# A change to a kernel

A Trainium2 kernel in raw Bass. Each change is traced through the code before it is run; then its result is given, and at the end why.

## The inputs

From the reference program:

~~~python
kernel_name = 'mk_gnn_ffn_d2_gnn_r16_5e4a3f'
~~~

The reference program's inputs, by name, type and shape:

~~~text
x: float32 [3125, 256]
src: int32 [53125]
dst: int32 [53125]
L0_gnn_Wl0: float32 [256, 512]
L0_gnn_bl0: float32 [512]
L0_gnn_Wr0: float32 [256, 512]
L0_gnn_gamma0: float32 [512]
L0_gnn_beta0: float32 [512]
L0_gnn_Wl1: float32 [512, 512]
L0_gnn_bl1: float32 [512]
L0_gnn_Wr1: float32 [512, 512]
L0_gnn_gamma1: float32 [512]
L0_gnn_beta1: float32 [512]
L0_gnn_Wl2: float32 [512, 256]
L0_gnn_bl2: float32 [256]
L0_gnn_Wr2: float32 [512, 256]
L0_gnn_gamma2: float32 [256]
L0_gnn_beta2: float32 [256]
L0_ffn_W_fx: float32 [256, 512]
L0_ffn_b_fx: float32 [512]
L0_ffn_W_x: float32 [256, 512]
L0_ffn_b_x: float32 [512]
L0_ffn_W_slice: float32 [64, 64]
L0_ffn_b_slice: float32 [64]
L0_ffn_W_q: float32 [64, 64]
L0_ffn_W_k: float32 [64, 64]
L0_ffn_W_v: float32 [64, 64]
L0_ffn_W_out: float32 [512, 256]
L0_ffn_b_out: float32 [256]
L0_ffn_temperature: float32 [1, 8, 1, 1]
L1_gnn_W1: float32 [256, 256]
L1_gnn_b1: float32 [256]
L1_gnn_W2: float32 [256, 256]
L1_gnn_b2: float32 [256]
L1_gnn_a: float32 [1]
L1_ffn_Wr: float32 [256, 8]
L1_ffn_br: float32 [8]
L1_ffn_ln_g: float32 [8, 256]
L1_ffn_ln_b: float32 [8, 256]
L1_ffn_W1: float32 [8, 256, 1024]
L1_ffn_b1: float32 [8, 1024]
L1_ffn_W2: float32 [8, 1024, 256]
L1_ffn_b2: float32 [8, 256]
~~~

## The kernel

This version passes the check below. Parts that the changes do not touch are left out, as marked.

~~~python
import concourse.bass as bass
from concourse import mybir
from contextlib import ExitStack, contextmanager
P = 128
N = 3125
EDGES = 53125
F = 256
HID = 512
T = -(-N // P)
TAIL = N - (T - 1) * P
BT = 5
NB = T // BT
BC = BT * P
TURNS = 3
XT = -(-TURNS * BT * BC // (2 * 256))
HB = BC // 2
LAST = N - (NB - 1) * BC - HB
NR = NB + 1
EC = -(-EDGES // P)
GQ = 8
GE = GQ * P
NG = EC // GQ
# ... lines 23 to 25 left out
LOOK = 4
# ... lines 27 to 32 left out
ASIZE = NB * P * AROW
# ... lines 34 to 56 left out
class Order:
    def __init__(self, eng, sem):
        self.eng, self.sem, self.base, self.n, self.turn, self.per = eng, sem, 0, 0, None, 0
    def mark(self, ins):
        ins.then_inc(self.sem, 1)
        self.n += 1
    def settle(self):
        if self.turn is None:
            self.eng.wait_ge(self.sem, self.base + self.n)
        else:
            self.eng.wait_ge(self.sem, self.turn * self.per + (self.base + self.n))
# ... lines 68 to 83 left out
def build(nc, x, src, dst, w, out):
    ctx = ExitStack()
    with ctx:
        def sb(name, shape, dt=fp32):
            return ctx.enter_context(nc.sbuf_tensor(name, shape, dt))
        def sem(name):
            return ctx.enter_context(nc.semaphore(name))
        def dram(name, shape, dt):
            return nc.dram_tensor(name, shape, dt, kind="Internal").ap()
        def runs(ap, **k):
            return ap.rearrange("p (a b) -> p a b", **k)
        at_flat = dram("at_counts", (ASIZE + GE * SPREAD, 1), fp16)
        odd_flat = dram("odd_counts", (ASIZE + GE * SPREAD, 1), fp16)
        ad_flat = dram("ad_counts", (ASIZE, 1), fp16)
        at = at_flat[0:ASIZE, :].rearrange("(b p r) a -> p b (r a)", b=NB, p=P)
        odd = odd_flat[0:ASIZE, :].rearrange("(b p r) a -> p b (r a)", b=NB, p=P)
        ad = ad_flat.rearrange("(b p r) a -> p b (r a)", b=NB, p=P)
        key_rows = dram("key_rows", (EC * P,), fp32)
# ... lines 102 to 138 left out
        def halves(d):
            return (runs(h16[:, 0:T * d], a=T), runs(h16[:, T * d:2 * T * d], a=T))
# ... lines 141 to 145 left out
        turned_rows16 = xrows[:, :, :].rearrange("p t c -> p (t c)").bitcast(fp16)
        odd_chunk = [turned_rows16[:, k * BT * BC:(k + 1) * BT * BC] for k in range(2)]
        turned = [runs(turned_rows16[:, s * BT * BC:(s + 1) * BT * BC], a=BT) for s in range(TURNS)]
# ... lines 149 to 159 left out
        eweight = ring[:, 832:832 + 2 * GE - P]
        weight_ps = ps[:, 4:8, :].rearrange("p k c -> p (k c)")[:, 0:2 * GE - P]
        krow = ring[:, 2752:2752 + LOOK * GE].rearrange("p (a c) -> p a c", a=LOOK)
        ejunk = [late[:, q * GE // 2:(q + 1) * GE // 2].bitcast(fp16) for q in range(6)] + [
            ring[:, 6848 + q * GE // 2:6848 + (q + 1) * GE // 2].bitcast(fp16) for q in range(GQ - 6)]
# ... lines 165 to 183 left out
        stage_rows = runs(harena[:, 6432:6432 + T * F], a=T)
# ... lines 185 to 206 left out
        zrows, negrows = (runs(harena[:, T * (F + 2) // 2 + k * BT * F:T * (F + 2) // 2 + (k + 1) * BT * F], a=BT) for k in range(2))
        urows = runs(harena[:, 0:BT * F], a=BT)
        conv_halves = []
        for k in range(2):
            c0 = k * T * (2 * F + 2)
            conv_halves.append((runs(h16[:, c0:c0 + T * (F + 2)], a=T), runs(h16[:, c0 + T * (F + 2):c0 + T * (2 * F + 2)], a=T)))
# ... lines 213 to 219 left out
        zrows_of = {3: zrows, 1: runs(tarena[:, T * F:T * F + BT * F], a=BT)}
        negrows_of = {3: negrows, 1: runs(tarena[:, T * F + BT * F:T * F + 2 * BT * F], a=BT)}
        wroute = late[:, 600:600 + 2 * EXPERTS].rearrange("p (d e) -> p d e", d=2)
        broute = late[0:1, 616:616 + EXPERTS]
        evec_in = late[0:96, 640:640 + P]
        evec = late[:, 768:768 + 96]
        xn = runs(tarena[:, T * F:2 * T * F], a=T)
        hot_lane = runs(tarena[:, 0:2 * T * P], a=2 * T)
        hot_column = harena[:, 0:2 * T * 2 * SC].rearrange("p (j v c) -> p j v c", j=2 * T, v=2)
        w1e = [ring[:, s * 4096:s * 4096 + 2048].rearrange("p (d h) -> p d h", d=2) for s in range(2)]
        w2e = [ring[:, s * 4096 + 2048:(s + 1) * 4096].rearrange("p (k o) -> p k o", k=EK) for s in range(2)]
        hT = [harena[:, s * 2048:(s + 1) * 2048].rearrange("p (k n) -> p k n", k=EK) for s in range(2)]
        xin = [runs(harena[:, 4096 + s * CT * F:4096 + (s + 1) * CT * F], a=CT) for s in range(2)]
        xeT = [runs(harena[:, 5120 + s * 2 * CAP:5120 + (s + 1) * 2 * CAP], a=2) for s in range(2)]
        yrow = [runs(harena[:, 6170 + s * CT * F:6170 + (s + 1) * CT * F], a=CT) for s in range(2)]
        b2e = [harena[:, 7200 + s * F:7200 + (s + 1) * F] for s in range(2)]
        evc = [harena[:, 7712 + s * EV:7712 + (s + 1) * EV] for s in range(2)]
        ids = harena[0:1, 7760:7760 + CHUNKS].bitcast(i32)
        lgt = late[:, 1540:1540 + T * EXPERTS].rearrange("p (t e) -> p t e", t=T)
        pri, count, place, seg_start = (
            harena[:, 8000 + k * T * EXPERTS:8000 + (k + 1) * T * EXPERTS].rearrange("p (t e) -> p t e", t=T) for k in range(4))
        sel1, sel2, picked = (late[:, 1740 + k * T * EXPERTS:1740 + (k + 1) * T * EXPERTS].rearrange("p (t e) -> p t e", t=T) for k in range(3))
        top1, top2 = (late[:, 2340 + k * T:2340 + (k + 1) * T] for k in range(2))
        gates = late[:, 2390:2390 + 2 * T].rearrange("p (k t) -> p k t", k=2)
        rank = late[:, 2440:2440 + EXPERTS]
        pri_b = late[:, 2450:2450 + BT * EXPERTS].rearrange("p (t e) -> p t e", t=BT)
        first_b = late[:, 2490:2490 + BT]
        gate1, gate2 = gates[:, 0, :], gates[:, 1, :]
        slot_at = harena[:, 9760:9760 + 2 * T].rearrange("p (k t) -> p k t", k=2)
        slot_i, column_i = (harena[:, 9810 + k * 2 * T:9810 + (k + 1) * 2 * T].bitcast(i32) for k in range(2))
        slot_column = harena[:, 10360:10360 + 2 * T]
        slot_lane = harena[:, 10410:10410 + 2 * T]
        past = harena[:, 9920:9921]
        slot_node, slot_gate = (harena[:, 10464 + k * SC:10464 + (k + 1) * SC] for k in range(2))
        slot_pad = harena[:, 10464 + 2 * SC:10464 + 3 * SC]
        from_row, to_row = (harena[:, 10464 + k * SC:10464 + (k + 1) * SC].bitcast(i32) for k in (3, 4))
        const_i = harena[:, 10784:10784 + P].bitcast(i32)
        node_i = harena[:, 10912:10912 + T].bitcast(i32)
        trash_i = harena[:, 10944:10944 + SC].bitcast(i32)
        unit_i = late[:, 2500:2516].bitcast(i32).rearrange("p (k e) -> p k e", k=2)
        unit_n, unit_end, unit_start, unit_seg = (late[:, 2516 + k * 16:2532 + k * 16] for k in range(4))
        pair_end, pair_start = unit_end[:, 0:EXPERTS], unit_start[:, 0:EXPERTS]
        single_end, single_start = unit_end[:, EXPERTS:2 * EXPERTS], unit_start[:, EXPERTS:2 * EXPERTS]
        pair_limit, pair_base, single_shift, spilled = (late[:, 2580 + k * EXPERTS:2580 + (k + 1) * EXPERTS] for k in range(4))
        spill = late[:, 2612:2613]
        single_no_i = harena[0:1, 9928:9928 + SINGLES].bitcast(i32)
        single_no, single_past, single_half, single_far = (harena[0:1, 9936 + k * SINGLES:9936 + (k + 1) * SINGLES] for k in range(4))
        chunk_no_i = harena[0:1, 9968:9968 + CHUNKS].bitcast(i32)
        chunk_no, chunk_of = harena[0:1, 10000:10000 + CHUNKS], harena[0:1, 10032:10032 + CHUNKS]
        passed = harena[0:1, 10064:10064 + CHUNKS * EXPERTS].rearrange("p (c e) -> p c e", c=CHUNKS)
        of_single = passed.rearrange("p (g j) e -> p g j e", j=TURN)[:, :, TURN - 1, :]
        past_single = late[0:1, 2620:2620 + SINGLES * EXPERTS].rearrange("p (c e) -> p c e", c=SINGLES)
        consts_ready, filled, edges_in, x_in, zero_ready, zeroed = map(sem, (
# ... lines 273 to 279 stand in the diff
        chunk_used = [sem(f"chunk_used{q}") for q in range(NB)]
        w0_in, wr1_in, wl1_in, w2_in = map(sem, ("first_weights_in", "wr1_in", "wl1_in", "w2_in"))
        dve_order, pool_order = sem("dve_order"), sem("pool_order")
        ln_var, ln_std, bn_done = map(sem, ("ln_var", "ln_std", "bn_done"))
        sc_col, sc_row, sc_pow, sc_all, sc_ready = map(sem, ("scale_columns", "scale_across", "scale_power", "scale_spread", "scale_ready"))
        ad_turned = [sem(f"ad_turned{s}") for s in range(TURNS)]
        ad_out = [sem(f"ad_stored{s}") for s in range(TURNS)]
        def fresh(tag, *names):
            return [sem(f"{tag}_{n}") for n in names]
        ent = [fresh(f"in{l}", "rows", "hi", "lo", "tps", "tcopied", "rps", "rdone") for l in range(3)] + [fresh("in3", "rows", "lo", "tps")]
        agg = [fresh(f"agg{l}", "mean", "ops", "odone") for l in range(3)]
        deg, degdone = fresh("agg0", "deg", "degdone")
        first_summed, half_summed = sem("first_features_summed"), sem("first_half_of_last_block_summed")
        late_w = sem("late_weights_in")
        f_rows, f_tps, f_tcp, f_lg, f_sub, f_exp, f_sw, f_used, f_swc = fresh(
            "ffn", "rows", "transposed", "copied", "logits", "shifted", "exps", "weights", "weights_used", "weightsT_copied")
        f_pe, f_dve, f_act, f_bias, f_sum, f_rps, f_x = fresh("ffn", "pe", "dve", "act", "bias_added", "weights_summed", "out_rows", "x")
        conv = fresh("conv_entry", "rows", "transposed", "copied", "products", "hi", "lo")
        c_bank, c_ones, c_square, c_norm, c_sum, c_deg, c_hi, c_read, c_h, c_x = fresh(
            "conv", "bank_summed", "ones", "squares", "norms", "squares_summed", "degrees", "hi", "sums_read", "hidden", "x")
        r_rows, r_tps, r_tcp, r_lg, r_lgc = fresh("route", "rows", "transposed", "copied", "logits", "logits_copied")
        r_dve, r_pe, r_act, r_const, r_hot = fresh("route", "dve", "pe", "act", "numbers", "one_hots")
        e_xn, xn_stored, r_rank = fresh("expert", "rows", "rows_stored", "ranks")
        row_in = [sem(f"chunk_rows_in{s}") for s in range(2)]
        e_in = [sem(f"chunk_vectors_in{s}") for s in range(2)]
        w1_in = [sem(f"expert_W1_in{s}") for s in range(2)]
        w2e_in = [sem(f"expert_W2_in{s}") for s in range(2)]
        e_tps, e_xe, e_hps, e_gelu, e_yps, e_b, e_y = fresh("expert", "transposed", "inputs", "hidden", "gelus", "outputs", "biased", "rows_out")
        moe_stored, y_added, y_used, out_stored = fresh("moe", "stored", "rows_added", "rows_used", "out_stored")
        block = ctx.enter_context(nc.Block())
        def nodes(b):
# ... lines 311 to 318 stand in the diff
            return ap.rearrange("p (h c) -> p h c", h=2)
        def three_stages(blocks, first, second, third, third_early=False):
            def turn(t, i):
                first(t, i)
                if third_early and (not isinstance(t, int) or t >= 2):
                    third(t - 2, (i - 2) % BT)
                if not isinstance(t, int) or t >= 1:
                    second(t - 1, (i - 1) % BT)
                if not third_early and (not isinstance(t, int) or t >= 2):
                    third(t - 2, (i - 2) % BT)
            for t in range(BT):
                turn(t, t)
            with blocks as b:
                for i in range(BT):
                    turn(b * BT + i, i)
            if third_early:
                third(T - 2, BT - 2)
            second(T - 1, BT - 1)
            if not third_early:
                third(T - 2, BT - 2)
            third(T - 1, BT - 1)
        def nothing(t, i):
            pass
        def before(i):
            return 2 if i >= 1 else 1
        def turn_out(k, i):
            return ps[:, i % 2, 0:F] if k == 0 else ps[:, 5, 0:F]
        def product_out(k, i):
            return ps[:, 2 + i % 2, 0:F] if k == 0 else ps[:, 6 + i % 2, 0:F]
        DIMS = [(2, 4), (4, 4), (4, 2)]
        PASSES = [1, 2, 1]
        FIRST = [0, NB, 3 * NB, 4 * NB]
        @block.sync
        def _(sp):
            sp.wait_ge(filled, 2)
            cut = (ER - 1) * RW
            for a, e in ((0, src), (1, dst)):
                for p0, p1 in ((0, 96), (96, ER - 1)):
                    sp.dma_start(eint[p0:p1, a, :], e[p0 * RW:p1 * RW].rearrange("(p c) -> p c", c=RW)).then_inc(edges_in, 16)
                sp.dma_start(eint[ER - 1:ER, a, 0:EDGES - cut], e[cut:EDGES].rearrange("(p c) -> p c", p=1)).then_inc(edges_in, 16)
            sp.dma_start(wx_in, w["L0_ffn_W_x"].rearrange("(d p) f -> p d f", p=P)).then_inc(fold_in, 16)
            sp.dma_start(wsl, w["L0_ffn_W_slice"]).then_inc(fold_in, 16)
            sp.dma_start(bxT, w["L0_ffn_b_x"].rearrange("(h c) -> c h", c=DH), allow_slow_non_contiguous=True).then_inc(fold_in, 16)
            sp.dma_start(temp_row, w["L0_ffn_temperature"].rearrange("a h b c -> a (h b c)")).then_inc(fold_in, 16)
            sp.dma_start(bsl_row, w["L0_ffn_b_slice"].rearrange("(a g) -> a g", a=1)).then_inc(fold_in, 16)
            sp.wait_ge(keys_dve, 1)
# ... lines 365 to 377 stand in the diff
                for q in range(NB):
                    sp.wait_ge(chunk_used[q], done)
                    sp.dma_start(chunk_flat[q], table[:, bass.ds(b, 1), q * BT * BC:(q + 1) * BT * BC].rearrange("p o e -> p (o e)")).then_inc(chunk_in[q], 16)
            def released(k, b):
                landed = sp.value_load(release[:, k, b:b + 1], min_val=GROUP, max_val=NG * GROUP)
                sp.nop(nofuse=True)
                sp.wait_ge((even_added, odd_added)[k], landed)
                sp.nop(nofuse=True)
            def load_even(n):
                b, q = n // NB, n % NB
                sp.wait_ge(chunk_used[q], b + 1)
                if n >= NB:
                    sp.wait_ge(sum_out[(n - NB) % 2], 16 * ((n - NB) // 2 + 1))
                sp.dma_start(chunk_flat[q], at[:, b, q * BT * BC:(q + 1) * BT * BC]).then_inc(chunk_in[q], 16)
            def load_odd(n):
                b, q = n // NB, n % NB
                if n >= 2:
                    sp.wait_ge(tables_summed, n - 1)
                sp.dma_start(odd_chunk[n % 2], odd[:, b, q * BT * BC:(q + 1) * BT * BC]).then_inc(odd_in[n % 2], 16)
            for b in range(NB - 1):
                released(0, b)
                released(1, b)
                for q in range(NB):
                    load_even(b * NB + q)
                    load_odd(b * NB + q)
            def half_of(table, q, h):
                return runs(table[:, NB - 1, q * BT * BC:(q + 1) * BT * BC], a=BT)[:, :, h * HB:(h + 1) * HB]
            def load_half_even(q, h):
                n = (NB - 1) * NB + q
                if h == 0:
                    sp.wait_ge(chunk_used[q], NB)
                    sp.wait_ge(sum_out[(n - NB) % 2], 16 * ((n - NB) // 2 + 1))
# ... lines 410 to 417 stand in the diff
                    load_half_even(q, h)
                released(1, NB - 1 + h)
                for q in range(NB):
                    load_half_odd(q, h)
            for k in range(2):
                sp.wait_ge(sum_out[k], 16 * len(range(k, NB * NB, 2)))
            for l in range(1, 3):
                with sp.Fori(0, NB) as b:
                    for k in range(PASSES[l]):
                        load_chunks(at, b, b * PASSES[l] + (FIRST[l] + k + 1))
            for s in range(TURNS):
                sp.wait_ge(ad_out[s], 16 * len(range(s, NB * NB, TURNS)))
            sp.dma_start(xrows[:, 0:XT, :], x[0:XT * P, :].rearrange("(t p) d -> p t d", p=P)).then_inc(x_in, 16)
            for c in range(4):
                with sp.Fori(0, NB) as b:
                    load_chunks(at if c % 2 == 0 else ad, b, b + (FIRST[3] + c * NB + 1))
            for q in range(NB):
                sp.wait_ge(chunk_used[q], FIRST[3] + 4 * NB + 1)
            sp.wait_ge(r_act, 2)
            for k0, k1, c0 in ((0, EK, 0), (EK, EK + 2, 64), (EK + 2, EV, 80)):
                sp.dma_start(evec_rows[:, :, k0:k1].rearrange("e p k -> p e k"),
                             evec[:, c0:c0 + EXPERTS * (k1 - k0)].rearrange("p (e k) -> p e k", e=EXPERTS), allow_slow_non_contiguous=True).then_inc(moe_stored, 16)
            sp.wait_ge(moe_stored, 16 * 3)
            sp.wait_ge(c_x, NB)
            sp.dma_start(x_sum[0:T * P, :].rearrange("(t p) d -> p t d", p=P), xrows[:, :, :]).then_inc(moe_stored, 16)
            sp.dma_start(x_sum[T * P:, :].rearrange("(t p) d -> p t d", p=P), xrows[:, 0:TR // P, :]).then_inc(moe_stored, 16)
            sp.wait_ge(r_dve, 2)
            def load_rows(c, s):
                e = bass.ds(sp.value_load(ids[:, bass.ds(c, 1)], min_val=0, max_val=EXPERTS - 1), 1)
                sp.dma_start(w1e[s], w["L1_ffn_W1"][e, :, :].rearrange("e (d p) h -> p (e d) h", p=P)).then_inc(w1_in[s], 16)
                sp.dma_start(evc[s], evec_rows[e, :, :].rearrange("e p k -> p (e k)")).then_inc(e_in[s], 16)
                return e
            def load_second(e, s):
                sp.dma_start(w2e[s], w["L1_ffn_W2"][e, :, :].rearrange("e (k p) o -> p (e k) o", p=P)).then_inc(w2e_in[s], 16)
                sp.dma_start(b2e[s], w["L1_ffn_b2"][e, :].rearrange("e o -> (e o)").partition_broadcast(P)).then_inc(w2e_in[s], 16)
            for s in range(2):
                load_second(load_rows(s, s), s)
            with sp.Fori(1, CHUNKS // 2) as g:
                for s in range(2):
                    sp.wait_ge(e_gelu, g * (2 * EK) + (s * EK - EK + 1))
                    sp.nop(nofuse=True)
                    e = load_rows(g * 2 + s, s)
                    sp.wait_ge(e_y, g * 2 + (s + 1))
                    sp.nop(nofuse=True)
                    load_second(e, s)
            sp.wait_ge(y_used, CHUNKS + 2)
            for b in range(0, NB, 2):
                r = slice(b * BC, min((b + 1) * BC, N))
                sp.dma_start(out[r, :], x_sum[r, :]).then_inc(out_stored, 16)
            sp.wait_ge(out_stored, 16 * NB)
        @block.gpsimd
        def _(pool):
# ... lines 470 to 478 left out
            o.mark(nc.gpsimd.memset(eweight, float(GE + 1)))
# ... lines 480 to 495 left out
            o.mark(nc.gpsimd.affine_select(out=eweight, in_=eweight, compare_op=ALU.is_gt, fill=1.0, base=GE - P,
                                           pattern=[[-1, 2 * GE - P]], channel_multiplier=1))
            o.settle()
            nc.gpsimd.tensor_copy(ident16[:, :], ident[:, :]).then_inc(consts_ready, 1)
            def add_group(g, table, added):
# ... lines 501 to 503 left out
                for c in range(g * GQ, (g + 1) * GQ):
                    nc.gpsimd.indirect_dma_start(
                        out=table, out_offset=bass.IndirectOffsetOnAxis(ap=eidx[:, c:c + 1], axis=0),
# ... lines 507 to 512 left out
            for g in range(0, NG, 2):
# ... lines 514 to 531 left out
            pool.dma_start(bout, w["L0_ffn_b_out"].partition_broadcast(P)).then_inc(late_w, 16)
            for k in range(2):
                pool.dma_start(wconv[k], w[f"L1_gnn_W{k + 1}"].rearrange("(d p) f -> p d f", p=P)).then_inc(late_w, 16)
                pool.dma_start(bconv[k], w[f"L1_gnn_b{k + 1}"].partition_broadcast(P)).then_inc(late_w, 16)
            pool.dma_start(slope, w["L1_gnn_a"].partition_broadcast(P)).then_inc(late_w, 16)
# ... lines 537 to 543 left out
            with pool.Fori(0, NB) as b:
                for i in range(BT):
                    r = bass.ds(b * BT + i, 1)
# ... lines 547 to 557 left out
            def gather_rows(c):
                for i in range(UNITS_OF[c]):
                    j = UNIT_AT[c] + i
                    nc.gpsimd.indirect_dma_start(out=xin[c % 2][:, i, :], out_offset=None, in_=xn_rows,
                                                 in_offset=bass.IndirectOffsetOnAxis(ap=from_row[:, j:j + 1], axis=0)).then_inc(row_in[c % 2], 16)
# ... lines 563 to 576 left out
            for c in range(CHUNKS):
                pool.wait_ge(e_y, c + 3)
                for i in range(UNITS_OF[c]):
                    j = UNIT_AT[c] + i
                    nc.gpsimd.indirect_dma_start(out=x_sum, out_offset=bass.IndirectOffsetOnAxis(ap=to_row[:, j:j + 1], axis=0),
# ... lines 582 to 588 left out
        def _(act):
# ... lines 590 to 600 left out
            for flat in (at_flat, odd_flat):
                act.dma_start(flat[ASIZE:ASIZE + GE * SPREAD, :].rearrange("(p n) a -> p (n a)", p=P), zeros16[:, 0:GE * SPREAD // P]).then_inc(zeroed, 16)
            clear(at, 0)
            clear(odd, 0)
# ... lines 605 to 609 left out
            for b in range(1, NB):
                act.wait_ge(zeroed, 32 * (b + 1))
                clear(at, b)
                clear(odd, b)
# ... lines 614 to 625 left out
            def half_nodes(b, h):
                return bass.ds(b * BC + h * HB, HB)
# ... lines 628 to 634 left out
            def half_done(l, b, h, c=HB):
                nfo = DIMS[l][1]
                rps, rdone = ent[l][5:7]
                for fo in range(nfo):
                    n = h * nfo + fo
                    wait(rps, b * (2 * nfo) + (n + 2))
                    nc.scalar.activation(tfeat[:, fo, bass.ds(b * BC + h * HB, c)], ps[:, 4 + n % 4, 0:c],
# ... lines 642 to 648 left out
            with act.Fori(0, NB) as b:
                for i in range(BT):
                    wait(rows, b * BT + (i + 1))
                    nc.scalar.activation(hh[:, bass.ds(b * BT + i, 1), :], urow[:, i:i + 1, :], ACT.Copy, scale=LN_SCALE).then_inc(hi, 1)
# ... lines 653 to 657 left out
            for n in range(NB * NB):
                b, q = n // NB, n % NB
                wait(tables_summed, n + 1 if b < NB - 1 else n + NB + 1)
# ... lines 661 to 682 left out
            for l in (1, 2):
# ... lines 684 to 688 left out
                def high_rows(b, tiles):
                    for i in tiles:
                        wait(tps, b * BT + (i + 2))
                        t = bass.ds(b * BT + i, 1)
# ... lines 693 to 737 left out
            def f_weights(t, i):
                wait(f_used, t + (BT + 1))
                nc.scalar.activation(tfeat[:, :, bass.ds(t * P, P)], ps[:, 2 + i % 2, :].rearrange("p (k c) -> p k c", k=4), ACT.Copy).then_inc(f_swc, 1)
# ... lines 741 to 753 left out
            def conv_high(t, i, k):
                wait(c_xps, t + (k * T + 1))
                nc.scalar.activation(conv_halves[0][0][:, bass.ds(t, 1), 0:F], product_out(k, i).unsqueeze(1), ACT.Copy, scale=scale_of(3 + k)[:, 0:1]).then_inc(c_high, 1)
# ... lines 757 to 762 left out
            def edge_high(c):
                wait(c_ones, 2)
                with act.Fori(0, NB) as b:
                    for i in range(BT):
                        wait(c_deg, b * BT + (c // 2 * T + i + 1))
                        nc.scalar.activation(conv_halves[1][0][:, bass.ds(b * BT + i, 1), 0:F], ps[:, i, 0:F].unsqueeze(1),
# ... lines 769 to 784 left out
            with act.Fori(0, NB) as b:
                blk = bass.ds(b * BT, BT)
# ... lines 787 to 792 left out
                act.dma_start(xn_rows[bass.ds(b * BC, BC), :].rearrange("(t p) d -> p t d", p=P), xn[:, blk, :]).then_inc(xn_stored, 16)
# ... lines 794 to 809 left out
        def _(dve):
# ... lines 811 to 840 left out
            o.mark(V.tensor_tensor(espare.rearrange("p (g q) -> p g q", q=GQ), etrash.unsqueeze(1).to_broadcast([P, NG, GQ]),
# ... lines 842 to 873 left out
            def row_stats(t):
                dve.nop(nofuse=True)
                r = bass.ds(t, 1)
                o.mark(V.bn_stats(ln_st[:, r, :].rearrange("p o s -> p (o s)"), xrows[:, r, :].rearrange("p o c -> p (o c)")))
            def layernorm_stats(k):
                o.settle()
                norm_variance(slice(0, T))
                dve.wait_ge(ln_std, k)
                step(V.reciprocal(ln_r[:, :], ln_s[:, :]))
            def normalized(dst_ap, t, rows=xrows):
                return V.tensor_scalar(dst_ap, rows[:, bass.ds(t, 1), :].rearrange("p o c -> p (o c)"), ln_mv[:, bass.ds(t, 1), 0], ln_r[:, bass.ds(t, 1)],
                                       ALU.subtract, ALU.mult)
            def half_scale(k, cols):
                V.tensor_reduce(scale_of(k)[:, 2:3], amax[:, 0:cols], AX.X, ALU.max).then_inc(sc_col, 1)
                scale_power(k)
                scale_back(k)
            def scale_power(k):
                dve.wait_ge(sc_row, k)
                step(V.tensor_reduce(sc1[:, 0:1], ps[0:1, 7, SCOL:SCOL + P], AX.X, ALU.max))
                step(V.tensor_scalar(sc1[:, 1:2], sc1[:, 0:1], 1e-30, None, ALU.max))
                V.tensor_scalar(sc1[:, 2:3].bitcast(i32), sc1[:, 1:2].bitcast(i32), 0x7F800000, None, ALU.bitwise_and).then_inc(sc_pow, 1)
            def scale_back(k):
                own = scale_of(k)
                dve.wait_ge(sc_all, k)
                step(V.tensor_scalar(own[:, 1:2], ps[:, 7, SCOL + P:SCOL + P + 1], 2.0 ** -13, None, ALU.mult))
                V.reciprocal(own[:, 0:1], own[:, 1:2]).then_inc(sc_ready, 1)
            def bn_bound(l):
                o.mark(V.scalar_tensor_tensor(out=amax[:, 0:4], in0=vec[l][:, 1, :], scalar=-1.0, in1=vec[l][:, 1, :], op0=ALU.mult, op1=ALU.max))
                o.mark(V.scalar_tensor_tensor(out=amax[:, 4:8], in0=vec[l][:, 2, :], scalar=-1.0, in1=vec[l][:, 2, :], op0=ALU.mult, op1=ALU.max))
                o.settle()
                step(V.scalar_tensor_tensor(out=amax[:, 0:4], in0=amax[:, 0:4], scalar=BN_BOUND, in1=amax[:, 4:8], op0=ALU.mult, op1=ALU.add))
            def block_releases():
                o.mark(V.tensor_copy(row_group, row_group_i))
                o.settle()
                step(V.scalar_tensor_tensor(out=eflt[:, 3, :], in0=eflt[:, 1, :], scalar=float((NB - 1) * BC + HB), in1=eflt[:, 3, :], op0=ALU.is_ge, op1=ALU.add))
                for b in range(NR):
                    o.mark(V.scalar_tensor_tensor(out=ejunk[0][0:ER, 0:RW].rearrange("p (a c) -> p a c", a=RQ), in0=eflt[:, 3, :].rearrange("p (a c) -> p a c", a=RQ),
                                                  scalar=float(b), in1=ones[0:ER, :].unsqueeze(1).to_broadcast([ER, RQ, P]), op0=ALU.is_equal, op1=ALU.mult,
                                                  accum_out=in_block[:, b:b + 1]))
                    o.settle()
                step(V.tensor_scalar(in_block, in_block, 0.5, None, ALU.is_ge))
                V.tensor_scalar(in_block, in_block, row_group, None, ALU.mult).then_inc(keys_dve, 1)
                dve.wait_ge(fold_pe, 5)
                V.tensor_reduce(last_group, ps[0:NR, 0, 0:ER], AX.X, ALU.max).then_inc(keys_dve, 1)
                dve.wait_ge(fold_pe, 6)
                groups, odd_groups = release[:, 2, :], release[:, 1, :]
                step(V.tensor_scalar(groups, ps[0:1, 0, P:P + NR], float(GE - RW), float(2 * GE), ALU.add, ALU.max))
                step(V.tensor_scalar(groups, groups, GE.bit_length() - 1, None, ALU.arith_shift_right))
                step(V.tensor_scalar(odd_groups, groups, 1, None, ALU.arith_shift_right))
                step(V.tensor_tensor(release[:, 0, :], groups, odd_groups, ALU.subtract))
                V.tensor_scalar(release[:, 0:2, :], release[:, 0:2, :], GROUP, None, ALU.mult).then_inc(keys_dve, 1)
# ... lines 925 to 931 stand in the diff
                                                     op0=ALU.is_equal, op1=ALU.mult, accum_out=ecount[:, s, q:q + 1])
                    ins.then_inc(compared, 1)
                    four = bass.ds(g, GQ)
                    dve.wait_ge(compared, i * LOOK + (ahead * LOOK + s + 1))
                    step(V.scalar_tensor_tensor(out=eshift[:, s, :], in0=ecount[:, s, :], scalar=float(GE + 1), in1=espare[:, four], op0=ALU.is_ge, op1=ALU.mult))
                    o.mark(V.tensor_scalar(evalue[:, four], ecount[:, s, :], float(GE), None, ALU.min))
                    V.tensor_tensor(eidx[:, four], eshift[:, s, :], ekey[:, four], ALU.add).then_inc(idx_ready, 1)
            edges_of(0, 0, range(0, 1))
            fold_weights()
            edges_of(0, 0, range(1, 2))
            fold_products()
            edges_of(0, 0, range(2, LOOK))
            edges_of(0, 1)
            dve.wait_ge(x_in, 32)
            with o.loop(T, 1) as t:
                row_stats(t)
            layernorm_stats(1)
            o.settle()
            block_releases()
            rows, hi, lo, tps, tcopied, rps, rdone = ent[0]
            hh, hl = halves(F)
            with o.loop_from(1, NB + 1, 2 * LOOK) as i:
                dve.wait_ge(tps, i)
                dve.wait_ge(hi, i * BT - (BT - 1))
                dve.wait_ge(lo, i * BT - (BT - 1))
                for k in range(BT):
                    normalized(urow[:, k, :], i * BT + (k - BT)).then_inc(rows, 1)
                edges_of(i, 1)
                for k in range(BT):
                    dve.wait_ge(hi, i * BT + (k + 2 - BT))
                    t = bass.ds(i * BT + (k - BT), 1)
                    V.scalar_tensor_tensor(out=hl[:, t, :], in0=urow[:, k:k + 1, :], scalar=LN_SCALE, in1=hh[:, t, :],
                                           op0=ALU.mult, op1=ALU.subtract).then_inc(lo, 1)
            with o.loop_from(NB + 2, NG // LOOK, 2 * LOOK) as i:
                edges_of(i, 0)
            for l in range(3):
                nfi, nfo = DIMS[l]
                np_ = PASSES[l]
                mean, ops, odone = agg[l]
                rdone = ent[l][6]
                dve.wait_ge(rdone, NB * 4 + 1 if l == 0 else NB * 2 * nfo + 4)
                inv = 1.0 / LN_SCALE if l == 0 else scale_of(l)[:, 1:2]
                def column_aggregate(fo):
                    o.settle()
                    o.mark(V.bn_aggr(bn_mv[:, fo, :], bn_st[:, fo, :, :].rearrange("p a s -> p (a s)")))
                def column_stats(b, fo, width):
                    dve.wait_ge(odone, b * nfo + (fo + 2))
                    for h in range(2):
                        c = HB if h == 0 else width
                        o.mark(V.bn_stats(bn_st[:, fo, bass.ds(b * 2 + h, 1), :].rearrange("p a s -> p (a s)"),
                                          tfeat[:, fo, bass.ds(b * BC + h * HB, c)]))
                def nothing_between(n):
                    pass
                def aggregated(b, width, between=nothing_between):
                    if l == 0:
                        dve.wait_ge(deg, b + 1)
                        d2 = two(deginv[:, nodes(b)])
                        step(V.tensor_scalar(d2, ps[:, 4:6, 0:HB], 1.0, None, ALU.max))
                        dve.nop(nofuse=True)
                        own = deginv[:, b * BC:min((b + 1) * BC, N)]
                        if b == NB - 1:
                            o.mark(V.memset(deginv[:, N:], 0.0))
                            o.settle()
                        V.reciprocal(own, own).then_inc(degdone, 1)
                        dve.wait_ge(degdone, b + 2)
                    if l < 2:
                        dve.wait_ge(ops, b * nfo + 1)
                    for k in range(np_):
                        for j in range(2):
                            if j == 0:
                                dve.wait_ge(first_summed, b * np_ + (FIRST[l] + k + 1))
                            else:
                                dve.wait_ge(chunk_used[NB - 1], b * np_ + (FIRST[l] + k + 2))
                            V.scalar_tensor_tensor(out=two(feat[:, 2 * k + j, :]), in0=ps[:, 2 * j:2 * j + 2, 0:HB], scalar=inv,
                                                   in1=two(deginv[:, nodes(b)]), op0=ALU.mult, op1=ALU.mult).then_inc(mean, 1)
                    between(0)
                    for fo in range(nfo):
                        if l < 2:
                            dve.wait_ge(ops, b * nfo + (fo + 2))
                            k = 4 + 2 * (fo % 2)
                            V.tensor_tensor(two(tfeat[:, fo, nodes(b)]), ps[:, k:k + 2, 0:HB], two(tfeat[:, fo, nodes(b)]), ALU.add).then_inc(odone, 1)
                        else:
                            dve.wait_ge(mean, b * 2 + (fo + 3))
                            V.tensor_tensor(tfeat[:, fo, nodes(b)], feat[:, fo, :], tfeat[:, fo, nodes(b)], ALU.add).then_inc(odone, 1)
                        if fo == 0:
                            between(1)
                        if fo >= 1:
                            column_stats(b, fo - 1, width)
                        if fo >= 2 and width != HB:
                            column_aggregate(fo - 2)
                    column_stats(b, nfo - 1, width)
                    between(2)
                def sum_tables(b, q):
                    n = b * NB + q
                    dve.wait_ge(chunk_in[q], 16 * (b + 1))
                    dve.wait_ge(odd_in[n % 2], 16 * (n // 2 + 1))
                    V.tensor_tensor(chunk_flat[q], chunk_flat[q], odd_chunk[n % 2], ALU.add).then_inc(tables_summed, 1)
# ... lines 1029 to 1037 stand in the diff
                    own = deginv[:, n0:n0 + c]
                    dve.wait_ge(deg, NB + h)
                    step(V.tensor_scalar(own, ps[:, 4 + h, 0:c], 1.0, None, ALU.max))
                    if h == 1:
                        o.mark(V.memset(deginv[:, N:], 0.0))
                        o.settle()
                    V.reciprocal(own, own).then_inc(degdone, 1)
                    dve.wait_ge(degdone, NB + 1 + h)
                    dve.wait_ge(ops, b * 4 + 1)
                    for j in range(2):
                        if h == 0:
                            dve.wait_ge(half_summed, j + 1)
                        elif j == 0:
                            dve.wait_ge(first_summed, NB)
                        else:
                            dve.wait_ge(chunk_used[NB - 1], NB + 1)
                        V.scalar_tensor_tensor(out=feat[:, j, h * HB:h * HB + c], in0=ps[:, 2 * j + h, 0:c], scalar=inv,
                                               in1=own, op0=ALU.mult, op1=ALU.mult).then_inc(mean, 1)
                    for fo in range(4):
                        mine = tfeat[:, fo, n0:n0 + c]
                        dve.wait_ge(ops, (b + h) * 4 + (fo + 2))
                        V.tensor_tensor(mine, ps[:, 4 + 2 * (fo % 2) + h, 0:c], mine, ALU.add).then_inc(odone, 1)
                        if fo >= 1:
                            half_stats(h, fo - 1)
                        if fo >= 2 and h == 1:
                            column_aggregate(fo - 2)
                    half_stats(h, 3)
                def half_stats(h, fo):
                    n0 = (NB - 1) * BC + h * HB
                    dve.wait_ge(odone, (NB - 1 + h) * 4 + (fo + 2))
                    o.mark(V.bn_stats(bn_st[:, fo, (NB - 1) * 2 + h, :], tfeat[:, fo, n0:n0 + half_width(h)]))
                if l == 0:
                    dve.wait_ge(w0_in, 16 * 11)
                    bn_bound(0)
                    half_scale(1, 4)
                    for q in range(NB):
                        sum_tables(0, q)
                    for b in range(NB - 1):
                        if b == NB - 2:
                            aggregated(b, HB)
                            break
                        for q in (0, 1):
                            sum_tables(b + 1, q)
                        def next_sums(n):
                            sum_tables(b + 1, 2 + n)
                        aggregated(b, HB, next_sums)
                elif l == 1:
                    aggregated(0, HB)
                    o.settle()
                    dve.wait_ge(w2_in, 32)
                    V.scalar_tensor_tensor(out=feat[:, :, :].rearrange("p a b -> p (a b)")[:, 0:1024], in0=wr[:, 1024:2048], scalar=1.0, in1=wr[:, 1024:2048],
# ... lines 1089 to 1117 left out
                if l == 0:
# ... lines 1119 to 1121 left out
                    with dve.Fori(0, NB) as b:
                        for i in range(BT):
                            dve.wait_ge(hi, b * BT + (i + 2))
                            t = bass.ds(b * BT + i, 1)
                            V.scalar_tensor_tensor(out=hl[:, t, :], in0=ps[:, i % 4:i % 4 + 1, :], scalar=scale_of(1)[:, 0:1], in1=hh[:, t, :],
                                                   op0=ALU.mult, op1=ALU.subtract).then_inc(lo, 1)
                elif l == 1:
# ... lines 1129 to 1131 left out
                    with dve.Fori(0, NB) as b:
                        for i in range(BT):
                            dve.wait_ge(hi, b * BT + (i + 2))
                            t = bass.ds(b * BT + i, 1)
                            V.scalar_tensor_tensor(out=hl[:, t, :], in0=ps[:, i % 4:i % 4 + 1, 0:F], scalar=scale_of(2)[:, 0:1], in1=hh[:, t, :],
                                                   op0=ALU.mult, op1=ALU.subtract).then_inc(lo, 1)
                else:
                    rows, lo, tps = ent[3]
                    dve.wait_ge(x_in, 48)
                    def add_gnn(t, i):
                        dve.wait_ge(tps, t + 2)
                        r = bass.ds(t, 1)
# ... lines 1144 to 1168 left out
            def f_softmax(t, i):
# ... lines 1170 to 1176 left out
                V.scalar_tensor_tensor(out=sweight[:, s, :].rearrange(H8, h=HEADS), in0=logit[:, s, :].rearrange(H8, h=HEADS),
                                       scalar=rowmask[:, bass.ds(t, 1)], in1=hrec[:, s, :].unsqueeze(2).to_broadcast([P, HEADS, G]),
# ... lines 1179 to 1244 left out
            def conv_low(t, i, k):
                hh, hl = conv_halves[0]
                dve.wait_ge(conv[4], t + (k * T + 1))
                V.scalar_tensor_tensor(out=hl[:, bass.ds(t, 1), :], in0=product_out(k, i).unsqueeze(1), scalar=scale_of(3 + k)[:, 0:1],
                                       in1=hh[:, bass.ds(t, 1), 0:F], op0=ALU.mult, op1=ALU.subtract).then_inc(conv[5], 1)
# ... lines 1250 to 1288 left out
            def edges_out(c):
                hh, hl = conv_halves[1]
                with o.loop(NB, BT) as b:
                    for i in range(BT):
# ... lines 1293 to 1296 left out
                        t = bass.ds(b * BT + i, 1)
# ... lines 1298 to 1313 left out
            def block_norm(b, rows, k):
                blk = bass.ds(b * BT, BT)
                dve.nop(nofuse=True)
                for i in range(BT):
                    t = bass.ds(b * BT + i, 1)
# ... lines 1319 to 1326 left out
            def take_logits(t0, n):
                here = lgt[:, bass.ds(t0, BT), :]
# ... lines 1329 to 1331 left out
            def router_picks(t0, n):
                blk = bass.ds(t0, BT)
# ... lines 1334 to 1344 left out
            def output_block(b):
                blk = bass.ds(b * BT, BT)
# ... lines 1347 to 1361 left out
                for i in range(BT):
                    o.mark(normalized(rows2[:, bass.ds(b * BT + i, 1), :].rearrange("p o c -> p (o c)"), b * BT + i))
                o.settle()
                block_norm(b, rows2, 1)
            def expert_inputs(b):
                for i in range(BT):
                    normalized(xn[:, bass.ds(b * BT + i, 1), 0:F].rearrange("p o c -> p (o c)"), b * BT + i, rows2).then_inc(e_xn, 1)
# ... lines 1369 to 1476 left out
            def chunk_out(c, s, unit, k):
# ... lines 1478 to 1482 left out
                V.tensor_tensor(rows, rows, slot_gate[:, bass.ds(unit, k)].unsqueeze(2).to_broadcast([P, k, F]), ALU.mult).then_inc(e_y, 1)
# ... lines 1484 to 1494 left out
        def _(pe):
# ... lines 1496 to 1572 left out
            def aggregate(l, b, k, width, last=HB, between=nothing_between):
# ... lines 1574 to 1577 left out
                for q in range(NB):
                    if l == 0:
                        pe.wait_ge(tables_summed, b * NB + (q + 1))
# ... lines 1581 to 1635 left out
            def aggregate_half(h):
# ... lines 1637 to 1641 left out
                for q in range(NB):
                    pe.wait_ge(tables_summed, b * NB + h * NB + (q + 1))
                    own = chunk[q][:, :, h * HB:h * HB + c]
                    for j in range(BT):
                        ins = M(ps[:, 4 + h, 0:c], ones16[:, :], own[:, j, :], start=(q + j == 0), stop=(q * BT + j == T - 1))
# ... lines 1647 to 1649 left out
                    for s, f in (sorted(order, key=lambda sf: sf[1]) if q in (0, NB - 1) else order):
# ... lines 1651 to 1653 left out
                        for part in (hh, hl):
                            ins = M(ps[:, 2 * f + h, 0:c], part[:, t, f * P:(f + 1) * P], own[:, s, :],
# ... lines 1656 to 1963 left out
~~~

## The check

Each version is built for the chip and then run in the instruction-level simulator with its race detector on. The run must end, and the outputs must be finite and agree with the reference within bounds. A version can fail by a data race, a semaphore race, a deadlock, NaN or inf, wrong values, a read of memory that it has not written, or a refusal by the build. The simulator fills memory that was never written with NaN and refuses most reads of bytes that still belong to an earlier tile. The race detector takes semaphore waits and drains, with what follows from them, as order. Queue order serves between TensorE's matmuls and transposes, except in the row-tile case below; on another engine it does not order a compute instruction's write after an earlier compute instruction's read, whatever the distance. It also counts as data races, when nothing orders them, two engines on one PSUM bank and 32-partition quadrant, reads included; two matmuls from different row tiles of one tiling mode into one bank and quadrant; and two Pool instructions in which different Q7 cores both read or both write the same 16 partitions, the cores being counted from each operand's start partition. A wait on an engine's compute instruction covers its earlier compute instructions. Most reads of SBUF or PSUM bytes last written under another tensor's name are refused, padding included.

## Change 1, to the kernel above

~~~diff
--- before.py
+++ after.py
@@ -273,7 +273,7 @@
             "consts_ready", "filled", "edges_in", "x_in", "zero_ready", "zeroed"))
         fold_in, fold_pe, fold_dve = map(sem, ("fold_in", "fold_pe", "fold_dve"))
         keys_dve, key_stored = map(sem, ("keys_dve", "key_stored"))
-        krow_in = [sem(f"krow_in{s}") for s in range(LOOK)]
+        piece_in = [sem(f"keys_or_last_piece_in{s}") for s in range(LOOK)]
         compared, idx_ready, even_added, odd_added, tables_summed = map(sem, ("compared", "idx_ready", "even_groups_added", "odd_groups_added", "tables_summed"))
         odd_in, sum_out = ([sem(f"{name}{k}") for k in range(2)] for name in ("odd_counts_in", "sums_stored"))
         chunk_in = [sem(f"chunk_in{q}") for q in range(NB)]
@@ -311,8 +311,13 @@
             return bass.ds(b * BC, BC)
         def half_width(h):
             return HB if h == 0 else LAST
+        odd_last = [runs(turned_rows16[:, 4800 + q * BT * HB:4800 + (q + 1) * BT * HB], a=BT) for q in range(NB)]
+        def last_in(q):
+            if q < LOOK:
+                return piece_in[q], 16 * (NG // LOOK + 1)
+            return odd_in[0], 16 * (-(-(NB * NB) // 2) + 1)
         def odd_half(m, h):
-            return runs(odd_chunk[m % 2], a=BT)[:, :, h * HB:(h + 1) * HB]
+            return runs(odd_chunk[m % 2][:, 0:BT * HB], a=BT)
         def scale_of(k):
             return sc[:, 4:7] if k in (2, 4) else sc[:, 0:3]
         def two(ap):
@@ -365,13 +370,13 @@
             sp.dma_start(key_rows.rearrange("(p c) -> p c", c=RW), ekeyT).then_inc(key_stored, 16)
             sp.wait_ge(key_stored, 16)
             for s in range(LOOK):
-                sp.dma_start(krow[:, s, :], key_rows[s * GE:(s + 1) * GE].partition_broadcast(P)).then_inc(krow_in[s], 16)
+                sp.dma_start(krow[:, s, :], key_rows[s * GE:(s + 1) * GE].partition_broadcast(P)).then_inc(piece_in[s], 16)
             sp.dma_start(xrows[:, 0:T - 1, :], x[0:(T - 1) * P, :].rearrange("(t p) d -> p t d", p=P)).then_inc(x_in, 16)
             sp.dma_start(xrows[0:TAIL, T - 1, :], x[(T - 1) * P:N, :]).then_inc(x_in, 16)
             with sp.Fori(0, NG // LOOK - 1) as i:
                 for s in range(LOOK):
                     sp.wait_ge(compared, LOOK * i + (s + 1))
-                    sp.dma_start(krow[:, s, :], key_rows[bass.ds(i * (LOOK * GE) + (s + LOOK) * GE, GE)].partition_broadcast(P)).then_inc(krow_in[s], 16)
+                    sp.dma_start(krow[:, s, :], key_rows[bass.ds(i * (LOOK * GE) + (s + LOOK) * GE, GE)].partition_broadcast(P)).then_inc(piece_in[s], 16)
             sp.wait_ge(idx_ready, NG)
             sp.wait_ge(keys_dve, 5)
             def load_chunks(table, b, done):
@@ -410,8 +415,11 @@
                 sp.dma_start(chunk[q][:, :, h * HB:(h + 1) * HB], half_of(at, q, h)).then_inc(chunk_in[q], 16)
             def load_half_odd(q, h):
                 m = (NB - 1) * NB + h * NB + q
-                sp.wait_ge(tables_summed, m - 1)
-                sp.dma_start(odd_half(m, h), half_of(odd, q, h)).then_inc(odd_in[m % 2], 16)
+                if h == 0:
+                    sp.wait_ge(tables_summed, m - 1)
+                    sp.dma_start(odd_half(m, h), half_of(odd, q, h)).then_inc(odd_in[m % 2], 16)
+                else:
+                    sp.dma_start(odd_last[q], half_of(odd, q, h)).then_inc(last_in(q)[0], 16)
             for h in range(2):
                 released(0, NB - 1 + h)
                 for q in range(NB):
@@ -925,7 +933,7 @@
                 dve.wait_ge(keys_dve, 5)
             def edges_of(i, ahead, groups=range(LOOK)):
                 for s in groups:
-                    dve.wait_ge(krow_in[s], i * 16 + (16 * ahead + 16))
+                    dve.wait_ge(piece_in[s], i * 16 + (16 * ahead + 16))
                     g = i * (LOOK * GQ) + (ahead * LOOK + s) * GQ
                     for q in range(GQ):
                         ins = V.scalar_tensor_tensor(out=ejunk[q], in0=krow[:, s, :], scalar=ekey[:, bass.ds(g + q, 1)], in1=weight_ps[:, GE - P - q * P:2 * GE - P - q * P],
@@ -1029,9 +1037,12 @@
                 def sum_half(q, h):
                     m = (NB - 1) * NB + h * NB + q
                     dve.wait_ge(chunk_in[q], 16 * (NB + h))
-                    dve.wait_ge(odd_in[m % 2], 16 * (m // 2 + 1))
+                    if h == 0:
+                        dve.wait_ge(odd_in[m % 2], 16 * (m // 2 + 1))
+                    else:
+                        dve.wait_ge(*last_in(q))
                     own = chunk[q][:, :, h * HB:(h + 1) * HB]
-                    V.tensor_tensor(own, own, odd_half(m, h), ALU.add).then_inc(tables_summed, 1)
+                    V.tensor_tensor(own, own, odd_half(m, h) if h == 0 else odd_last[q], ALU.add).then_inc(tables_summed, 1)
                 def aggregated_half(h):
                     b, c = NB - 1, half_width(h)
                     n0 = b * BC + h * HB
~~~

### Trace

1. Hunks in order.
 - `krow_in` becomes `piece_in`, LOOK = 4 semaphores.
 - New `odd_last[q]` views over `turned_rows16`, i.e. over `xrows`. New `last_in(q)` returns a semaphore and target. `odd_half` now takes columns 0 to BT*HB of `odd_chunk[m % 2]`.
 - Two SP key loads increment `piece_in[s]`.
 - `load_half_odd`: h = 0 as before; h = 1 drops `sp.wait_ge(tables_summed, m - 1)`, writes `odd_last[q]`, and increments `last_in(q)[0]`.
 - `edges_of` waits on `piece_in[s]`.
 - `sum_half`: h = 1 waits on `last_in(q)` and adds `odd_last[q]`.

2. Constants. N = 3125, T = 25, BT = NB = 5, BC = 640, HB = 320, LAST = 245. EC = 416, NG = 52, NG // LOOK = 13. `XT = -(-TURNS * BT * BC // (2 * 256))` = ceil(9600 / 512) = 19. No hunk touches `XT` or `TURNS`.

3. Rename. The three printed uses of `krow_in` (two loads, one wait) are all renamed. Each `piece_in[s]` receives 16 from the first load and 12 × 16 from `sp.Fori(0, NG // LOOK - 1)`, so 208 in all. `last_in` for q < 4 gives 16 × 14 = 224, the 14th increment. Can the 14th meet an earlier key wait? SP passes `sp.wait_ge(idx_ready, NG)` long before, and the 52nd `idx_ready` comes after every `edges_of` wait on DVE. Closed.

4. Count for q = 4. Even m from 0 to 24 are 13 loads on `odd_in[0]`, 208. `last_in(4)` gives 16 × (13 + 1) = 224, so the target is exact. For h = 0, m = 20..24, `16 * (m // 2 + 1)` gives 208 at m = 24 and 192 at m = 23 on `odd_in[1]`. Values agree.

5. Can the load of `odd_last[4]` supply part of the 208 that `sum_half(4, 0)` awaits? Between the two loads SP does `released(0, 5)`, five `load_half_even(q, 1)`, `released(1, 5)` and the loads of `odd_last[0..3]`; none visibly waits for the m = 24 load. The Trainium skill's DMA page warns of just this: two DMAs in flight on one semaphore can fill the count together. The existing `chunk_in[q]` looks similar for q = 3 and 4: its h = 1 load is issued after `tables_summed` ≥ 23, which covers the sums for q = 0..2 only, and `sum_half(3, 0)` may not yet have passed its wait for 80. That version passes, which suggests that this shape is not reported, though it does not prove the new one safe. Lines in the pool that could add order are left out. It stays a possible fault.

6. Extent of `odd_last`. `xrows` viewed as fp16 holds 25 × 512 = 12800 columns. Each piece is BT × HB = 1600 columns: q = 0 at 4800 to 6400, q = 1 at 6400 to 8000, q = 2 at 8000 to 9600, q = 3 at 9600 to 11200, q = 4 at 11200 to 12800. The last ends exactly at the edge, so nothing is out of bounds. The source `half_of(odd, q, 1)` is [P, 5, 320] and the destination is [P, 5, 320], so shapes match; both operands of the add are fp16 [P, 5, 320] in SBUF.

7. Overlap with the odd buffers. `odd_half` uses 0 to 1600 for even m and 3200 to 4800 for odd m; neither meets 4800 onward. A full `odd_chunk[1]` covers 3200 to 6400 and so overlaps `odd_last[0]`. Its last use is n = 19, released by `tables_summed` = 20. SP has already passed `tables_summed` ≥ 23 at m = 24, so that read is done before `odd_last[0]` is written. This one is ordered.

8. Overlap with the first use of `xrows`. `row_stats` and `normalized` read all 25 tiles on DVE. They precede the final `edges_of`, whose `idx_ready` increments reach 52, and SP waits for 52 before any table load. A wait on an engine's compute instruction covers its earlier compute instructions, so the overwrite does not race with them.

9. Overlap with `turned`. `turned[s]` spans 0 to 9600, now overlapping `odd_last[0..2]`. The writers of `turned` are in lines left out. Before the change the last halves sat in 0 to 6400, so the writers of `turned[0]` and `turned[1]` had to follow those sums; for `turned[2]` (6400 to 9600) the printed lines do not show it. Open, not needed for the finding below.

10. Who restores `xrows` after it serves as scratch? After layers 1 and 2, SP waits on `ad_out` and issues `sp.dma_start(xrows[:, 0:XT, :], x[0:XT * P, :]...).then_inc(x_in, 16)`. With XT = 19 this covers fp16 columns 0 to 9728, enough for the old use up to 9600. `odd_last[3]` and `odd_last[4]` write 9600 to 12800, so columns 9728 to 12800, tiles 19 to 24, now hold fp16 counts and are not restored by this load.

11. Could another load restore tiles 19 to 24? `x_in` gets two increments at the start (32) and one from this reload, and `dve.wait_ge(x_in, 48)` before `add_gnn` matches exactly these three. No other printed load writes `xrows` from `x`.

12. Are the lost tiles read? `add_gnn(t, i)` follows the 48 wait and walks rows with `r = bass.ds(t, 1)`; its body is left out. The partial reload is itself the evidence that `xrows` holds the residual input there, with tiles 19 to 24 meant to survive from the first load. Later `sp.dma_start(x_sum[0:T * P, :]..., xrows[:, :, :])` sends all 25 tiles to `x_sum`, from which `out` is copied. Tiles 19 to 24 are nodes 2432 to 3124, 693 of 3125.

13. What value results? The counts are small non-negative fp16 integers, mostly 0. Two zeros read as fp32 give 0; a count of 1 in the high half gives a word such as 0x3C000000, about 0.008. So x for those nodes is replaced by about zero: finite, not NaN. The bytes were written, and through a view of the same tensor `xrows`, so a refusal for unwritten or foreign bytes does not apply. The residual x of 693 nodes is lost, which is far beyond a rounding bound.

14. Weighing. The lost input rows do not depend on timing: `odd_last[3]` and `odd_last[4]` are always loaded and `XT` always stops at 19. The shared count on `odd_in[0]` in step 5 would be met earlier, but resembles the tolerated `chunk_in` shape and is only possible. The build has nothing printed to refuse. The forecast is a run that ends with finite outputs that differ from the reference in nodes from 2432 on.

Verdict before the run: it gives wrong values (chance of passing: 4 in 100).

### Result

The version failed with a semaphore race.

~~~text
SemaphoreRace: SP (I-389) increments semaphore 120:odd_counts_in0 from 208 to 224 and is not ordered after DVE (I-5877)'s wait for it >= 208, which can be met by SP (I-355) (incremented it to 208) and also by this update: on hardware the wait may pass after either.
~~~

## Trying a fix

Step 5 named it: I-355 is the m = 24 load reaching 208, I-5877 the wait in `sum_half(4, 0)`, I-389 the load of `odd_last[4]` reaching 224. `key_stored`, whose only printed wait SP already passed, can count that load. Steps 10 to 12 also need mending.

~~~diff
--- before.py
+++ after.py
@@ -13,5 +13,5 @@
 BC = BT * P
 TURNS = 3
-XT = -(-TURNS * BT * BC // (2 * 256))
+XT = -(-(2 * TURNS + 1) * BT * BC // (4 * 256))
 HB = BC // 2
 LAST = N - (NB - 1) * BC - HB
@@ -312,9 +312,9 @@
         def half_width(h):
             return HB if h == 0 else LAST
-        odd_last = [runs(turned_rows16[:, 4800 + q * BT * HB:4800 + (q + 1) * BT * HB], a=BT) for q in range(NB)]
+        odd_last = [runs(turned_rows16[:, k * BT * HB:(k + 1) * BT * HB], a=BT) for k in (1, 3, 4, 5, 6)]
         def last_in(q):
             if q < LOOK:
                 return piece_in[q], 16 * (NG // LOOK + 1)
-            return odd_in[0], 16 * (-(-(NB * NB) // 2) + 1)
+            return key_stored, 32
         def odd_half(m, h):
             return runs(odd_chunk[m % 2][:, 0:BT * HB], a=BT)
~~~

The load on `key_stored` follows SP's own wait for 16, and DVE awaits 32. The seven pieces now end at column 11200, so `XT` = 22 restores every overwritten tile and leaves the padding of tile 24 alone. Piece 1 reuses columns last read by n = 18, already covered by `tables_summed` at least 23. Left-out writers of `turned` or another use of `key_stored` remain the risk; both likely are harmless. Chance of passing: 86 in 100.

The patched version passed the check.

The pass confirms that no race is reported once `key_stored` counts the `odd_last[4]` load, and that the outputs agree; the patched version was not run on a chip. It cures the shared count and adds no wait, so the h = 1 loads stay free of `tables_summed`. It gives up a smaller reload: `XT` grows from 19 to 22. No run tested the placement and `XT` hunks alone, and left-out uses of `key_stored` or `turned` were guessed at.

## Why change 1 failed

The rule is the message's, and the Trainium skill's DMA page gives its ground: DMAs in flight on one semaphore can fill each other's counts. An uncounted increment is safe when ordered after the wait, or after the increments which that wait counted. Before the change, the next `odd_in[0]` load after m = 24 was m = 26, behind `tables_summed` ≥ 25, and the 25th sum is `sum_half(4, 0)`. That dropped wait was the protection.

A chip could be harmed (not run): with both loads in flight, engine increments of the later one can bring the count to its target while part of the earlier piece is still stale.

The trace in hindsight. Step 5 had the fault and let it go: "That version passes, which suggests that this shape is not reported". That compared it with `chunk_in[q]` and overlooked the direct comparison: the dropped `sp.wait_ge(tables_summed, m - 1)`, which guarded `odd_in[0]`. Step 4 checked only that the target is exact, not who may supply the earlier count. Step 14 then ranked the race as merely possible; the checker needs only a missing order. Its forecast of a run that ends, and the verdict of wrong values, missed the failure that was reported.

The loss of `x` in steps 10 to 13 agrees with the code, but no run shows it: the race stopped the failing run first, and the patched version does not have it. There the pieces end at column 11200, while `XT` = 22 restores up to column 11264.

To carry over. When a change moves a DMA onto a semaphore that another load already uses, or drops a wait before such a DMA, check that the new increment is ordered after every wait for the earlier count, or after the increments that wait counted. An exact final total does not show that.
